# A change to a kernel

A Trainium2 kernel in raw Bass. Each change is traced through the code before it is run; then its result is given, and at the end why.

## The inputs

From the reference program:

~~~python
kernel_name = 'mk_gnn_resnorm_d4_gnn_r32_5a6bf7'
~~~

The reference program's inputs, by name, type and shape:

~~~text
x: float32 [3125, 128]
src: int32 [100000]
dst: int32 [100000]
edge_attr_64: float32 [100000, 64]
edge_type_32: int32 [100000]
edge_type_500: int32 [100000]
L0_gnn_rel_embedding: float32 [500, 128]
L0_gnn_W_e1: float32 [128, 384]
L0_gnn_W_e2: float32 [1, 128]
L1_gnn_Wq: float32 [128, 128]
L1_gnn_bq: float32 [128]
L1_gnn_Wk: float32 [128, 128]
L1_gnn_bk: float32 [128]
L1_gnn_Wv: float32 [128, 128]
L1_gnn_bv: float32 [128]
L1_gnn_We: float32 [64, 128]
L1_gnn_Wskip: float32 [128, 128]
L1_gnn_bskip: float32 [128]
L1_gnn_g1: float32 [128]
L1_gnn_b1: float32 [128]
L1_gnn_g2: float32 [128]
L1_gnn_b2: float32 [128]
L1_gnn_Wf1: float32 [128, 512]
L1_gnn_bf1: float32 [512]
L1_gnn_Wf2: float32 [512, 128]
L1_gnn_bf2: float32 [128]
L2_gnn_W_r: float32 [32, 128, 128]
L2_gnn_Wq_w: float32 [128, 128]
L2_gnn_Wq_b: float32 [128]
L2_gnn_Wk_w: float32 [384, 128]
L2_gnn_Wk_b: float32 [128]
L2_gnn_rule_emb: float32 [100, 128]
L2_gnn_bias: float32 [128]
L2_gnn_ln_gamma: float32 [128]
L2_gnn_ln_beta: float32 [128]
L2_gnn_rule_ids: int32 [4]
L3_gnn_W1_l: float32 [128, 128]
L3_gnn_W1_r: float32 [128, 128]
L3_gnn_att1: float32 [4, 32]
L3_gnn_b1: float32 [128]
L3_gnn_W2_l: float32 [128, 128]
L3_gnn_W2_r: float32 [128, 128]
L3_gnn_att2: float32 [4, 32]
L3_gnn_b2: float32 [128]
~~~

## The kernel

This version passes the check below. Parts that the changes do not touch are left out, as marked.

~~~python
import concourse.bass as bass
from concourse import mybir
from contextlib import ExitStack, contextmanager
F32, BF16 = mybir.dt.float32, mybir.dt.bfloat16
I32, U32, U16, U8 = mybir.dt.int32, mybir.dt.uint32, mybir.dt.uint16, mybir.dt.uint8
ALU = mybir.AluOpType
ACT = mybir.ActivationFunctionType
AX = mybir.AxisListType
ENG = mybir.EngineType
P = 128
N, E, D = 3125, 100000, 128
NT = (N + P - 1) // P
NPAD = NT * P
NLAST = N - (NT - 1) * P
RELS, TYPES = 500, 32
ED = 64
ROWS = 125
ECOL, NCOL = E // ROWS, N // ROWS
ACOL = ECOL + NCOL
ALL = E + N
U = 4
C = 16
HD = 8
G = -(-(ALL // P + NT) // C)
SEQ = G * P
BOTH = 4 * NT
# ... lines 27 to 32 stand in the diff
STEPS = C // U
# ... lines 34 to 38 left out
class Count:
    def __init__(self, sem):
        self.sem, self.n = sem, 0
# ... lines 42 to 44 left out
    def wait(self, eng):
        eng.wait_ge(self.sem, self.n)
    def link(self, eng, ins):
        self.inc(ins)
        self.wait(eng)
class Marks:
    pass
class Step:
# ... lines 53 to 57 left out
    def wait(self, eng):
        eng.wait_ge(self.count.sem, self.i * self.per + (self.count.n + self.k))
    def link(self, eng, ins):
        self.inc(ins)
        self.wait(eng)
    def wait_for(self, eng, k):
        eng.wait_ge(self.count.sem, self.i * self.per + (self.count.n + k))
# ... lines 65 to 72 left out
def gnn_kernel(nc, A, out):
    ctx = ExitStack()
    with ctx:
        nc_dram = lambda name, shape, dt=F32: nc.dram_tensor("scr_" + name, shape, dt, kind="Internal")
# ... lines 77 to 82 stand in the diff
            def rows_moved(self, n):
                return moved[:n]
            def __call__(self, name):
                self.counts.append(Count(self.stack.enter_context(nc.semaphore(name))))
# ... lines 87 to 93 left out
                    def _(sp):
                        for c in self.counts:
                            sp.sem_clear(c.sem)
                self.stack.close()
        d_dst = nc_dram("tab_dst", [NPAD, W0])
        d_kv = nc_dram("tab_kv", [NPAD, 2 * D])
# ... lines 100 to 105 stand in the diff
        ident = sb("ident", [P, P])
# ... lines 107 to 113 left out
        eid_i = sb("eid_i", [P, LIST_COLS], U32)
# ... lines 115 to 119 left out
        sbt = sb("sbt", [1, EG * C + U], I32)
# ... lines 121 to 124 left out
        XT = sb("xt", [P, SEQ])
        FW = sb("fw", [P, SEQ])
# ... lines 127 to 131 left out
        def over(buf, at, shape, dt=F32, parts=P):
# ... lines 133 to 146 left out
        at = Marks()
        def constants():
            sem = Phase()
            s_x, s_p, s_v = sem("c_x"), sem("c_pool"), sem("c_vec")
            with sem.block() as block:
# ... lines 152 to 183 left out
                def _(sp):
                    sp.wait_ge(s_v.sem, 1)
                    s_x.inc(sp.dma_start(X[:, 0:NT - 1, :],
# ... lines 187 to 192 stand in the diff
        SK, SW = over(LAF, 0, [COLS]), over(LAF, COLS, [COLS])
        SBUCKETS = over(LAF, 2 * COLS, [COLS], BF16)
        SJUNK = over(LAF, 2 * COLS + COLS // 2, [COLS], BF16)
        SIGNED = over(LAF, 3 * COLS, [BOTH + 1])
# ... lines 197 to 214 left out
        def records():
            sem = Phase()
            s_l, s_v, s_a, s_pe, s_p = sem("r_l"), sem("r_v"), sem("r_a"), sem("r_pe"), sem("r_p")
            dst, kind, src, rel = (over(FW, i * ECOL, [ECOL], I32, ROWS) for i in range(4))
# ... lines 219 to 226 left out
            with sem.block() as block:
                @block.sync
                def _(sp):
                    for t, name in ((dst, "dst"), (kind, "edge_type_32"), (src, "src"), (rel, "edge_type_500")):
                        s_l.inc(sp.dma_start(t, A[name].rearrange("(p c) -> p c", p=ROWS)), 16)
                @block.gpsimd
                def _(pool):
                    s_p.inc(pool.iota(node, [[1, NCOL]], base=0, channel_multiplier=NCOL))
                    s_p.inc(pool.iota(own, [[64, NCOL]], base=TYPES, channel_multiplier=64 * NCOL))
                    s_p.inc(pool.iota(eid[:, 0:ECOL], [[1, ECOL]], base=0, channel_multiplier=ECOL))
                    s_p.inc(pool.iota(number, [[0, 1]], base=0, channel_multiplier=1, allow_small_or_imprecise_dtypes=True))
                    s_p.inc(pool.iota(ENDS[:, 0:NT], [[64 * P, NT]], base=64 * (P - NIL) - 1, channel_multiplier=0,
                                      allow_small_or_imprecise_dtypes=True))
                    s_p.inc(pool.iota(LEVELS, [[-1, BOTH]], base=0, channel_multiplier=0, allow_small_or_imprecise_dtypes=True))
# ... lines 241 to 285 left out
                def _(act):
                    act.wait_ge(s_v.sem, at.buckets)
                    for d in range(half):
                        if d:
                            act.wait_ge(s_a.sem, d)
                        s_a.inc(act.activation(junk[1], buckets, ACT.Sign, bias=LEVELS[:, d:d + 1],
                                               accum_out=signed[:, d + 1:d + 2]))
                @block.tensor
                def _(pe):
                    pe.wait_ge(s_v.sem, at.counted)
                    add_counts(pe, s_pe, NT)
        def records_by_src():
            sem = Phase()
            s_v, s_pe, s_p = sem("rs_v"), sem("rs_pe"), sem("rs_p")
            with sem.block() as block:
                @block.gpsimd
                def _(pool):
                    s_p.inc(pool.iota(ENDS, [[2 * P, BOTH]], base=2 * P - 1 - NILS, channel_multiplier=0,
                                      allow_small_or_imprecise_dtypes=True))
                @block.vector
                def _(dve):
# ... lines 307 to 311 left out
                    fill_up(dve, s_v, SK, float(NILS), BOTH)
                    s_v.wait(dve)
                    s_v.inc(dve.tensor_scalar(KA, SK, signs[:, 0:1], None, ALU.mult))
                @block.tensor
# ... lines 316 to 322 stand in the diff
            steps = [(k, j) for k in range(1, 18) for j in range(k - 1, -1, -1)]
            last = len(steps) - 1
# ... lines 325 to 342 left out
            with sem.block() as block:
                @block.vector
                def _(dve):
                    for s, (k, j) in enumerate(steps):
# ... lines 347 to 355 left out
                        if s:
                            dve.wait_ge(s_v.sem, at.keys)
# ... lines 358 to 386 left out
                def _(pe):
                    for s in range(len(steps)):
                        if turned(s):
                            for b, t, n in ((bank(s), (KA, KB)[s % 2], key_done[s]), (bank(s) + 2, (WA, WB)[s % 2], word_done[s - 1])):
                                pe.wait_ge(s_v.sem, n)
# ... lines 392 to 398 stand in the diff
            s_v, s_pe, s_p, s_c = sem(tag + "_v"), sem(tag + "_pe"), sem(tag + "_p"), sem(tag + "_c")
            cum, found = over(XT, 6440, [n]), FOUND[:, 0:n]
            tile_no, tiles = over(XT, 6410, [8], F32, Q), over(XT, 6420, [8], F32, Q)
            begun = over(XT, 2048, [8, n], F32, Q)
            flat = over(XT, 5000, [tiles_n], I32, 1)
            rec = over(FW, 0, [tiles_n, 2])
            to = rec.rearrange("p (q b) w -> p w b q", b=8)
            with sem.block() as block:
# ... lines 407 to 412 stand in the diff
                    v.inc(dve.memset(into[:, :], 0))
                    if n == BOTH:
# ... lines 415 to 437 left out
                def _(act):
                    for h in range(2):
                        act.wait_ge(s_pe.sem, h + 3)
                        s_c.inc(act.activation(to[:, 0, h * 4:(h + 1) * 4, :],
                                               PS[:, 6 + h, 0:4 * Q].rearrange("p (b q) -> p b q", b=4), ACT.Copy))
                @block.tensor
                def _(pe):
# ... lines 445 to 449 left out
                    pe.wait_ge(s_v.sem, at.placed)
# ... lines 451 to 458 left out
        def source_list(rec):
# ... lines 460 to 464 left out
            with sem.block() as block:
                @block.vector
                def _(dve):
                    s_v.inc(dve.tensor_copy(keyi, rec[:, :, 0]))
                    s_v.link(dve, dve.tensor_scalar(reli, word, P - 1, None, ALU.bitwise_and))
                    s_v.inc(dve.tensor_scalar(SDST[:, 0:EG * C].bitcast(I32), word, 9, 4095, ALU.logical_shift_right, ALU.bitwise_and))
                    s_v.link(dve, dve.tensor_scalar(keyi, keyi, 2 * P - 1, None, ALU.bitwise_and))
# ... lines 472 to 477 stand in the diff
            kind = over(XT, 0, [G * C], I32)
            pad = over(XT, G * C, [G * C])
            key = rec[:, :, 0]
            word = rec.bitcast(I32)[:, :, 1]
# ... lines 482 to 495 left out
        PLACE = sb("place", [P, 2, 2 * P])
        def turn(tag, src, dst):
# ... lines 498 to 501 left out
            with sem.block() as block:
                @block.vector
                def _(dve):
                    for h in range(2):
                        dve.sem_inc(s_here[h].sem, 1)
                    with dve.Fori(0, G // 4) as i:
                        for h in range(2):
                            dve.wait_ge(s_turned[h].sem, i + 1)
                            dve.tensor_copy(PLACE[:, h, :], src[:, bass.ds((i * 4 + 2 * h) * P, 2 * P)])\
                                .then_inc(s_here[h].sem, 1)
                @block.tensor
                def _(pe):
                    for h in range(2):
                        pe.sem_inc(s_turned[h].sem, 1)
# ... lines 516 to 523 left out
                def _(act):
                    for h in range(2):
                        act.sem_inc(s_copied[h].sem, 1)
                    with act.Fori(0, G // 4) as i:
                        for h in range(2):
# ... lines 529 to 535 stand in the diff
            keyi = over(FW, G * C, [G, C], I32)
            rep = over(TT, 0, [G, C, HD])
            by_group = rec.rearrange("p c g w -> p w g c")
            gc = lambda t: t[:, 0:G * C].rearrange("p (g c) -> p g c", c=C)
            with sem.block() as block:
                @block.vector
                def _(dve):
# ... lines 543 to 558 left out
                    s_v.link(dve, dve.tensor_copy(keyi, by_group[:, 0]))
# ... lines 560 to 565 stand in the diff
            with sem.block() as block:
                @block.tensor
                def _(pe):
                    pe.matmul(PS[:, 2, 0:1], up8[:, :], LAF[:, SEQ - 1:SEQ], start=True, stop=True)
                    pe.matmul(PS[:, 2, 1:2], down8[:, :], LAF[:, 0:1], start=True, stop=True).then_inc(s_pe.sem, 1)
                @block.vector
                def _(dve):
# ... lines 573 to 578 left out
                    s_v.inc(dve.tensor_reduce(whole[:, 1:2], flag[:, 1:SEQ + 1], AX.X, ALU.min))
        WCAT = over(TT, 0, [512])
        BIAS = over(TT, 512, [512], F32, 1)
        XT5 = over(TT, 1024, [5, P])
# ... lines 583 to 589 stand in the diff
            s_here, s_stored = sem(tag + "_here"), sem(tag + "_stored")
            turns, whole = NT // 5, 16 * len(sends)
            qt = QT[:, 0:NT * keep].rearrange("p (t q) -> p t q", q=keep)
            with sem.block() as block:
                @block.tensor
                def _(pe):
                    def turn_tile(j):
                        pe.transpose(PS[:, j % 2, 0:P], FIVE[:, j, :], ident[:, :]).then_inc(s_t.sem, 1)
                    with pe.Fori(0, turns) as i:
                        pe.wait_ge(s_here.sem, i + 1)
                        turn_tile(0)
                        for j in range(5):
# ... lines 602 to 605 left out
                            m = pe.matmul(PS[:, 2 + j, 0:width], XT5[:, j, :], WCAT[:, 0:width], start=True, stop=not bias)
# ... lines 607 to 612 stand in the diff
                    with act.Fori(0, turns) as i:
                        act.wait_ge(s_t.sem, i * 5 + 1)
                        act.activation(FIVE, src[:, bass.ds(i * 5, 5), :], ACT.Copy).then_inc(s_here.sem, 1)
# ... lines 616 to 619 left out
                def _(dve):
                    dve.sem_inc(s_v.sem, 5)
                    dve.sem_inc(s_stored.sem, 5)
                    with dve.Fori(0, turns) as i:
                        for j in range(5):
                            dve.wait_ge(s_pe.sem, i * 5 + j + 1)
                            at = bass.ds(i * 5 + j, 1)
# ... lines 627 to 634 left out
                def _(sp):
                    base = sends[0][0]
                    with sp.Fori(0, turns) as i:
# ... lines 638 to 647 left out
                        for j in range(5):
                            sp.wait_ge(s_st[j].sem, i * whole + whole)
                            sp.sem_inc(s_stored.sem, 1)
        class Norms:
# ... lines 652 to 669 left out
            def roots(self, act):
                for n in self.asked:
                    act.wait_ge(self.s_v.sem, n)
# ... lines 673 to 683 stand in the diff
        ATT = over(FW, 2048, [2, U, P], F32, ED)
        SUM = over(FW, 3072, [2, U, D])
        PROD = over(FW, 4096, [2, U, D])
        VOUT = over(TT, 0, [T, U, D])
# ... lines 688 to 695 left out
        def ask(dve, idx, rows, at):
            return dve.tensor_copy(idx, rows[:, bass.ds(at, U)])
        def gather(pool, idx, table, ring, s_land):
            for j in range(U):
                pool.indirect_dma_start(out=ring[:, j, :], out_offset=None, in_=table,
                                        in_offset=bass.IndirectOffsetOnAxis(ap=idx[:, j:j + 1], axis=0))\
                    .then_inc(s_land.sem, 16)
        def tiles_of(eng, which, table, at, n=C, top=NT - 1):
            _, tiles = nc.values_load_multi_w_load_instructions(
                table[0:1, bass.ds(at, n)], engines=(which,), min_val=0, max_val=top,
                skip_runtime_bounds_check_because="the sort writes tile numbers below NT")
            return tiles
        def scores(tag, kind, table, width, qw):
            mha, rules, gat = kind == "mha", kind == "rules", kind == "gatv2"
            sem = Phase()
            s_done = sem(tag + "_done")
            s_gate, s_gate2 = sem(tag + "_gate"), sem(tag + "_gate2")
            s_land = sem.rows_moved(T)
            s_spill, s_stored = [sem(f"{tag}_spill{k}") for k in range(T)], sem(tag + "_stored")
# ... lines 715 to 722 stand in the diff
            def qps(b):
# ... lines 724 to 726 left out
            with sem.block() as block:
                @block.gpsimd
                def _(pool):
                    with pool.Fori(0, G) as i:
                        for k in range(T):
                            if not mha:
                                pool.wait_ge(s_stored.sem, i * T + k + 1)
# ... lines 734 to 746 stand in the diff
                    for b in range(2):
                        one_hot(dve, OH16[:, b, :, :], dl, b * U).then_inc(s_oh.sem, 1)
                    with dve.Fori(0, G) as i:
                        t = Step(s_v, i, T * ops)
                        for k in range(T):
# ... lines 752 to 754 left out
                            dve.wait_ge(s_land[k].sem, i * landed + (s_land[k].n + landed))
# ... lines 756 to 788 left out
                def _(pe):
# ... lines 790 to 804 left out
                    with pe.Fori(0, G) as i:
                        tiles = tiles_of(pe, ENG.PE, bt, i * C + U)
# ... lines 807 to 813 stand in the diff
                                m.then_inc(s_at.sem, 1)
                            pe.wait_ge(s_ohc.sem, i * T + k + 2)
# ... lines 816 to 826 left out
                def _(act):
                    def copy_one_hots(b):
                        act.activation(OHT[:, b, :, :], turned(b), ACT.Copy).then_inc(s_ohc.sem, 1)
# ... lines 830 to 845 stand in the diff
                        sp.wait_ge(s_spill[k].sem, i * 16 + 16)
                        sp.sem_inc(s_stored.sem, 1)
                    sp.sem_inc(s_stored.sem, T)
                    with sp.Fori(0, G) as i:
                        for k in range(T):
                            if mha:
                                sp.wait_ge(s_v.sem, i * (T * ops) + k * ops + 1)
                            else:
                                sp.wait_ge(s_land[k].sem, i * landed + (s_land[k].n + landed))
                            rows = VOUT[:, k, :, :] if mha else RING[:, k, :, 0:D]
                            sp.dma_start(d_spill[bass.ds(i, 1), :, k * U:(k + 1) * U, :]
                                         .rearrange("g p c d -> (g p) c d"), rows).then_inc(s_spill[k].sem, 16)
# ... lines 858 to 868 left out
        def softmax(tag, flag, whole, divide, scale=1.0):
# ... lines 870 to 874 left out
            with sem.block() as block:
                @block.vector
                def _(dve):
                    v = s_v
                    def ask(what):
                        stages.append((v.n, what))
                        dve.wait_ge(s_pe.sem, len(stages))
# ... lines 882 to 937 left out
                def _(act):
                    act.wait_ge(s_v.sem, at.shifted)
                    act.activation(XT[:, :], XT[:, :], ACT.Exp, scale=scale).then_inc(s_a.sem, 1)
# ... lines 941 to 944 left out
        def aggregate(tag, labels, heads, add, eps=0.0):
            sem = Phase()
            s_v, s_sum = sem(tag + "_v"), sem(tag + "_sum")
            s_land = [sem(f"{tag}_land{k}") for k in range(T)]
            s_end = sem(tag + "_end")
            W = D + heads
            landed = 16
# ... lines 952 to 965 left out
            with sem.block() as block:
                @block.vector
                def _(dve):
                    def build(t, i, k):
                        dve.wait_ge(s_land[k].sem, i * landed + (s_land[k].n + landed))
# ... lines 971 to 979 left out
                    def turn_of(i, last):
# ... lines 981 to 999 left out
                    for k in range(2):
                        build(s_v, 0, k)
                        s_v.wait(dve)
                        dve.sem_inc(s_v.sem, U)
# ... lines 1004 to 1012 left out
                    rows = total[:, :, 0:D]
# ... lines 1014 to 1034 left out
                def _(pool):
                    for k in range(T):
                        distance(pool, hot(k), labels, k * U).then_inc(s_dist.sem, 1)
                    with pool.Fori(1, G) as i:
                        for k in range(T):
                            pool.wait_ge(s_sum.sem, i * T + (k + 1 - T))
                            distance(pool, hot(k), labels, i * C + k * U).then_inc(s_dist.sem, 1)
                @block.scalar
                def _(act):
                    act.sem_inc(s_sq.sem, 1)
# ... lines 1045 to 1056 left out
                def _(sp):
                    def load(i, k):
                        sp.dma_start(VIN[:, k, :, :], d_spill[bass.ds(i, 1), :, k * U:(k + 1) * U, :]
                                     .rearrange("g p c d -> (g p) c d")).then_inc(s_land[k].sem, 16)
# ... lines 1061 to 1066 left out
            for k in range(T):
                s_land[k].n += landed * G
# ... lines 1069 to 1075 stand in the diff
            REL = over(FW, 512, [4, D], F32, ROWS)
# ... lines 1077 to 1080 left out
            with sem.block() as block:
                @block.sync
                def _(sp):
# ... lines 1084 to 1089 stand in the diff
                    for a in range(3):
# ... lines 1091 to 1100 left out
                def _(dve):
# ... lines 1102 to 1111 left out
                    s_v.inc(dve.tensor_copy(WREL[:, D:D + 1], PS[:, 1, 1:2]))
# ... lines 1113 to 1120 stand in the diff
            s_v, s_pe, s_a = sem("l0r_v"), sem("l0r_pe"), sem("l0r_a")
            whole = NT * P
            with sem.block() as block:
                @block.vector
                def _(dve):
                    s_v.inc(dve.tensor_tensor(each, bc(ident[:, :], 1, NT), bc(QT0[:, :, D], 2, P), ALU.mult))
                @block.tensor
                def _(pe):
                    pe.wait_ge(s_v.sem, 1)
# ... lines 1130 to 1135 stand in the diff
                        a, z = b * 512, min(whole, b * 512 + 512)
                        act.wait_ge(s_pe.sem, b + 1)
                        s_a.inc(act.activation(flat(ALPHAS)[:, a:z], PS[:, b, 0:z - a], ACT.Copy))
        def layer0_edges(tag):
# ... lines 1140 to 1149 left out
            s_gate = sem(tag + "_gate")
            s_land = sem.rows_moved(T)
            landed = 16 * U
# ... lines 1153 to 1155 left out
            turned = lambda k: PS[:, 4 + k % 2, 0:256].bitcast(BF16)
# ... lines 1157 to 1167 stand in the diff
                        for j in range(U):
                            ins = dve.tensor_scalar(ONE[:, k, j, :], iota16[:, :], rdl[:, bass.ds(at + j, 1)], None, ALU.is_equal)
# ... lines 1170 to 1174 left out
                    for k in range(T - 1):
                        ask(dve, I1[:, k, :], SDST, k * U).then_inc(s_done.sem, 1)
# ... lines 1177 to 1181 left out
                    dve.sem_inc(s_v.sem, per)
                    s_v.n += per
                    with dve.Fori(0, EG) as i:
                        tiles = tiles_of(dve, ENG.DVE, sbt, i * C, C + U)
                        t = Step(s_v, i, T * per)
                        for k in range(T):
# ... lines 1188 to 1194 left out
                            dve.wait_ge(s_land[k].sem, i * landed + (s_land[k].n + landed))
# ... lines 1196 to 1201 left out
                            ask(dve, I1[:, (k - 1) % T, :], SDST, i * C + (k + 3) * U).then_inc(s_done.sem, 1)
# ... lines 1203 to 1208 left out
                    dve.wait_ge(s_sum.sem, EG * T + 1)
# ... lines 1210 to 1245 left out
                def _(act):
# ... lines 1247 to 1252 left out
                    with act.Fori(0, EG) as i:
                        for k in range(T):
                            act.wait_ge(s_v.sem, i * (T * per) + (base + k * per + 4))
                            act.activation(SC[:, k, 2, :], SC[:, k, 1, :], ACT.Exp, scale=-1.0).then_inc(s_w.sem, 1)
                            act.wait_ge(s_t.sem, i * T + k + 3)
# ... lines 1258 to 1264 stand in the diff
            S, Z = over(TT, 4200, [NT]), over(TT, 4232, [NT])
            own = over(FW, 0, [NT, D])
            with sem.block() as block:
                @block.vector
                def _(dve):
# ... lines 1270 to 1276 left out
                    v.link(dve, dve.tensor_tensor(own, own, ACC[:, :, 0:D], ALU.add))
# ... lines 1278 to 1287 stand in the diff
            with sem.block() as block:
                @block.sync
                def _(sp):
                    for n, w in enumerate(names):
                        s_l.inc(sp.dma_start(WCAT[:, n * D:(n + 1) * D], A["L1_gnn_W" + w][:, :]), 16)
                        s_l.inc(sp.dma_start(BIAS[:, n * D:(n + 1) * D], row_of("L1_gnn_b" + w)), 16)
                    s_l.wait(sp)
                @block.vector
                def _(dve):
# ... lines 1297 to 1303 stand in the diff
            with sem.block() as block:
                @block.sync
                def _(sp):
                    s_l.inc(sp.dma_start(WE, A["L1_gnn_We"][:, :]), 16)
                    s_l.wait(sp)
# ... lines 1309 to 1314 left out
                def _(dve):
                    s_v.link(dve, dve.tensor_scalar(off, dlm[:, 0:G * C].rearrange("p (g c) -> p g c", c=C),
                                                    NEG, -BIG, ALU.is_ge, ALU.mult))
                    s_v.inc(dve.tensor_tensor(LA[:, :, :, :], LA[:, :, :, :], bc(off, 3, HD), ALU.add))
# ... lines 1319 to 1343 left out
                def _(dve):
                    dve.wait_ge(s_l.sem, 128)
                    norms.norm(dve, H, over(FW, 0, [NT, D]), RWS[:, 0, :], RWS[:, 1, :])
                @block.scalar
                def _(act):
                    norms.roots(act)
# ... lines 1350 to 1354 left out
            with sem.block() as block:
                @block.gpsimd
                def _(pool):
                    pool.sem_inc(s_t.sem, 1)
                    with pool.Fori(0, NT // 5) as i:
                        pool.wait_ge(s_t.sem, i * 5 + 1)
                        pool.tensor_copy(hin, H[:, bass.ds(i * 5, 5), :]).then_inc(s_here.sem, 1)
                @block.tensor
                def _(pe):
# ... lines 1364 to 1370 left out
                    pe.sem_inc(s_add.sem, 1)
# ... lines 1372 to 1383 left out
                def _(act):
                    with act.Fori(0, NT // 5) as i:
                        for j in range(5):
                            act.wait_ge(s_up.sem, i * 5 + j + 1)
                            for c in range(4):
                                act.activation(gT[:, j, c, :], PS[:, 1 + j, c * P:(c + 1) * P], ACT.Gelu, bias=BF1[:, c:c + 1])\
                                   .then_inc(s_g.sem, 1)
                @block.vector
                def _(dve):
# ... lines 1393 to 1395 left out
                    with dve.Fori(0, NT // 5) as i:
                        turned(i, 0)
                        for j in range(5):
# ... lines 1399 to 1401 left out
                            at = bass.ds(i * 5 + j, 1)
                            dve.tensor_tensor(HID[:, at, :], H[:, at, :], PS[:, 6:7, 0:D], ALU.add).then_inc(s_add.sem, 1)
# ... lines 1404 to 1408 left out
                def _(dve):
                    norms.norm(dve, HID, over(FW, 0, [NT, D]), RWS[:, 2, :], RWS[:, 3, :])
                    s_v.link(dve, dve.tensor_tensor(X[:, :, :], X[:, :, :], HID, ALU.add))
                    norms.norm(dve, X[:, :, :], over(FW, 0, [NT, D]))
                @block.scalar
                def _(act):
                    norms.roots(act)
        def layer2():
# ... lines 1417 to 1424 left out
            RID = over(FW, 660, [1], U32, 4)
# ... lines 1426 to 1430 left out
            with sem.block() as block:
# ... lines 1432 to 1442 left out
                def _(pool):
                    pool.wait_ge(s_id.sem, 16)
                    pool.indirect_dma_start(out=RULE, out_offset=None, in_=A["L2_gnn_rule_emb"][:, :],
                                            in_offset=bass.IndirectOffsetOnAxis(ap=RID, axis=0)).then_inc(s_r.sem, 16)
                    s_r.n += 16
                    s_r.wait(pool)
# ... lines 1449 to 1484 left out
            with sem.block() as block:
                @block.gpsimd
                def _(pool):
                    with pool.Fori(0, NT) as i:
                        pool.wait_ge(s_t.sem, i + 1)
                        pool.tensor_copy(xin, X[:, bass.ds(i, 1), :]).then_inc(s_here.sem, 1)
                @block.tensor
                def _(pe):
                    pe.sem_inc(s_t.sem, 1)
# ... lines 1494 to 1501 left out
                def copies(eng, copy, h):
                    eng.sem_inc(s_c[h].sem, 2)
                    with eng.Fori(0, NT) as i:
                        if h == 1:
                            eng.wait_ge(s_t.sem, i + 2)
                            copy(xT, PS[:, 4, 0:P]).then_inc(s_tc.sem, 1)
                        for n in range(h, 8, 2):
                            m = n // 4
                            eng.wait_ge(s_stored.sem, i * 2 + m + 1)
                            eng.wait_ge(s_pe.sem, i * 8 + n + 1)
                            copy(stages[m][:, n % 4, :], PS[:, n % 2 + 2 * (n // 2 % 2), :]).then_inc(s_c[h].sem, 1)
                @block.vector
                def _(dve):
                    copies(dve, dve.tensor_copy, 0)
                @block.scalar
                def _(act):
                    copies(act, lambda o, i: act.activation(o, i, ACT.Copy), 1)
                @block.sync
                def _(sp):
                    sp.sem_inc(s_stored.sem, 2)
                    with sp.Fori(0, NT) as i:
# ... lines 1523 to 1527 left out
                        for m in range(2):
                            sp.wait_ge(s_st[m].sem, i * 16 + 16)
                            sp.sem_inc(s_stored.sem, 1)
# ... lines 1531 to 1540 left out
                def _(dve):
                    al = ALPHA.rearrange("p (g c) -> p g c", c=C)
                    s_v.link(dve, dve.tensor_reduce(al, LA[:, :, :, 0:4], AX.X, ALU.add))
                    s_v.inc(dve.tensor_scalar(al, al, 0.25, None, ALU.mult))
# ... lines 1545 to 1551 left out
                def _(sp):
                    for n, w in enumerate(("bias", "ln_gamma", "ln_beta")):
                        s_l.inc(sp.dma_start(ROW2[:, n, :], rows_of("L2_gnn_" + w)), 16)
                @block.vector
                def _(dve):
                    dve.wait_ge(s_l.sem, 48)
                    s_v.link(dve, dve.tensor_tensor(H, H, bc(ROW2[:, 0, :], 1, NT), ALU.add))
                    norms.norm(dve, H, over(FW, 0, [NT, D]), ROW2[:, 1, :], ROW2[:, 2, :])
                    s_v.link(dve, dve.tensor_scalar(H, H, 0.0, None, ALU.max))
                    s_v.link(dve, dve.tensor_tensor(X[:, :, :], X[:, :, :], H, ALU.add))
                    norms.norm(dve, X[:, :, :], over(FW, 0, [NT, D]))
                @block.scalar
                def _(act):
                    norms.roots(act)
        def gatv2(n, src, final):
# ... lines 1567 to 1571 left out
                def _(sp):
                    s_l.inc(sp.dma_start(WCAT[:, 0:D], A[f"L3_gnn_W{n}_r"][:, :]), 16)
                    s_l.inc(sp.dma_start(WCAT[:, D:2 * D], A[f"L3_gnn_W{n}_l"][:, :]), 16)
                    s_l.inc(sp.dma_start(ATTW, A[f"L3_gnn_att{n}"].rearrange("h c -> (h c)").rearrange("(a m) -> a m", a=1)
                                         .to_broadcast([P, D])), 16)
                    s_l.wait(sp)
# ... lines 1578 to 1588 left out
            with sem.block() as block:
                @block.sync
                def _(sp):
                    s_l.inc(sp.dma_start(ROW1, rows_of(f"L3_gnn_b{n}")), 16)
                    s_l.wait(sp)
                    if final:
                        sp.wait_ge(s_v.sem, at.final)
# ... lines 1596 to 1611 left out
                def _(act):
                    norms.roots(act)
        constants()
        records()
# ... lines 1616 to 1629 stand in the diff
        turn("dt", TT, LAF)
# ... lines 1631 to 1650 left out
~~~

## The check

Each version is built for the chip and then run in the instruction-level simulator with its race detector on. The run must end, and the outputs must be finite and agree with the reference within bounds. A version can fail by a data race, a semaphore race, a deadlock, NaN or inf, wrong values, a read of memory that it has not written, or a refusal by the build. The simulator fills memory that was never written with NaN and refuses most reads of bytes that still belong to an earlier tile.

## Change 1, to the kernel above

~~~diff
--- before.py
+++ after.py
@@ -27,6 +27,7 @@
 EG = -(-((E + (P - 1) * BOTH) // P) // C)
 LIST_COLS = max(EG, G) * C + C
 NIL = 4095
+SLOTS = 20
 NILS = 32767
 BIG = 1.0e30
 NEG = 256.0
@@ -77,6 +78,10 @@
         def sb(name, shape, dt=F32):
             return ctx.enter_context(nc.sbuf_tensor("sb_" + name, shape, dt))
         moved = [Count(ctx.enter_context(nc.semaphore(f"rows_moved{k}"))) for k in range(5)]
+        attr_gate = Count(ctx.enter_context(nc.semaphore("attr_gate")))
+        attr_here = [Count(ctx.enter_context(nc.semaphore(f"attr_here{n}"))) for n in range(SLOTS + 1)]
+        attr_kept = [Count(ctx.enter_context(nc.semaphore(f"attr_kept{n}"))) for n in range(SLOTS + 1)]
+        attr_index = Count(ctx.enter_context(nc.semaphore("attr_index")))
         class Phase:
             def __init__(self):
                 self.stack, self.counts = ExitStack(), []
@@ -100,6 +105,7 @@
         d_xl = nc_dram("tab_xl", [NPAD, D])
         d_msg = nc_dram("tab_msg", [NPAD * TYPES, 2 * D])
         d_spill = nc_dram("spill", [G, P, C, D])
+        d_attr = nc_dram("attr", [G, P, C, ED])
         X = sb("x", [P, NT, D])
         ACC = sb("acc", [P, NT, W0])
         QT = sb("qt", [P, NT * LQ])
@@ -187,6 +193,7 @@
                                          A["x"][0:(NT - 1) * P, :].rearrange("(t p) d -> p t d", p=P)), 16)
                     s_x.inc(sp.dma_start(X[0:NLAST, NT - 1, :], A["x"][(NT - 1) * P:N, :]), 16)
                     s_x.wait(sp)
+        T = STEPS
         LAF = LA[:, :, :, :].rearrange("p g c h -> p (g c h)")
         KA, KB = over(TT, 0, [COLS]), over(TT, COLS, [COLS])
         WA, WB = over(TT, 2 * COLS, [COLS]), over(TT, 3 * COLS, [COLS])
@@ -316,7 +323,7 @@
                 def _(pe):
                     pe.wait_ge(s_v.sem, 2)
                     add_counts(pe, s_pe, BOTH)
-        def sort(tag, counts):
+        def sort(tag, counts, attrs=(0, 0)):
             sem = Phase()
             s_v, s_a, s_pe, s_count = sem(tag + "_v"), sem(tag + "_a"), sem(tag + "_pe"), sem(tag + "_count")
             mask = [over(TT, 4 * COLS + h * (COLS // 4), [COLS // 2], U16) for h in range(2)]
@@ -392,7 +399,13 @@
                                 for c in range(8):
                                     m = pe.transpose(psum(b)[:, c * P:(c + 1) * P], t[:, c * P:(c + 1) * P], ident[:, :])
                                 s_pe.inc(m)
-        def place(tag, n, tiles_n, into):
+                @block.gpsimd
+                def _(pool):
+                    fetch_attrs(pool, attrs)
+                @block.sync
+                def _(sp):
+                    store_attrs(sp, attrs)
+        def place(tag, n, tiles_n, into, attrs=(0, 0)):
             Q = tiles_n // 8
             assert Q * 8 == tiles_n
             sem = Phase()
@@ -407,6 +420,7 @@
                 @block.gpsimd
                 def _(pool):
                     s_p.inc(pool.iota(tile_no, [[1, 8]], base=0, channel_multiplier=8, allow_small_or_imprecise_dtypes=True))
+                    fetch_attrs(pool, attrs)
                 @block.vector
                 def _(dve):
                     v = s_v
@@ -472,6 +486,29 @@
                     s_v.inc(dve.tensor_copy(rdl[:, 0:EG * C], reli))
                     s_v.inc(dve.tensor_copy(sdl[:, 0:EG * C], keyi))
         LIST = over(KEPT, 0, [C, G, 4], I32)
+        ATTRS = over(LAF, 0, [SLOTS + 1, U, ED])
+        ATTR_ROWS = over(LAF, (SLOTS + 1) * U * ED, [U], I32)
+        def attr_rows(pool, rows, slot):
+            for j in range(U):
+                pool.indirect_dma_start(out=ATTRS[:, slot, j, :], out_offset=None, in_=A["edge_attr_64"][:, :],
+                                        in_offset=bass.IndirectOffsetOnAxis(ap=rows(j).bitcast(U32), axis=0))\
+                    .then_inc(attr_here[slot].sem, 16)
+        def fetch_attrs(pool, span):
+            for s in range(*span):
+                g, k, slot = s // (T - 1), s % (T - 1), s % SLOTS
+                if s >= SLOTS:
+                    pool.wait_ge(attr_kept[slot].sem, 16 * (s // SLOTS))
+                pool.sem_inc(attr_gate.sem, 1)
+                attr_rows(pool, lambda j: LIST[:, k * U + j, g, 2:3], slot)
+        def store_attrs(sp, span):
+            for s in range(*span):
+                g, k, slot = s // (T - 1), s % (T - 1), s % SLOTS
+                sp.wait_ge(attr_here[slot].sem, 16 * U * (s // SLOTS + 1))
+                sp.dma_start(d_attr[g, :, k * U:(k + 1) * U, :], ATTRS[:, slot, :, :]).then_inc(attr_kept[slot].sem, 16)
+        def attr_kept_all(eng):
+            for n in range(SLOTS):
+                eng.wait_ge(attr_kept[n].sem, 16 * len(range(n, (T - 1) * G, SLOTS)))
+            eng.wait_ge(attr_kept[SLOTS].sem, 16 * G + 16)
         def target_list(rec):
             sem = Phase()
             s_v = sem("tl_v")
@@ -529,7 +566,7 @@
                             act.wait_ge(s_turned[h].sem, i + 2)
                             act.activation(dst[:, bass.ds((i * 4 + 2 * h) * P, 2 * P)], PS[:, h, 0:2 * P], ACT.Copy)\
                                .then_inc(s_copied[h].sem, 1)
-        def keys(tag, rec, shift, first):
+        def keys(tag, rec, shift, first, attrs=(0, 0), stores=(0, 0)):
             sem = Phase()
             s_v = sem(tag + "_v")
             keyf, tmp = over(FW, 0, [G, C]), over(FW, 2 * G * C, [G, C])
@@ -560,6 +597,14 @@
                     if shift:
                         s_v.link(dve, dve.tensor_scalar(keyi, keyi, shift, None, ALU.logical_shift_right))
                     s_v.inc(dve.tensor_copy(rep, bc(keyi, 3, HD)))
+                @block.gpsimd
+                def _(pool):
+                    fetch_attrs(pool, attrs)
+                @block.sync
+                def _(sp):
+                    store_attrs(sp, stores)
+                    if first:
+                        attr_kept_all(sp)
         def flags(tag, flag, whole):
             sem = Phase()
             s_v, s_pe = sem(tag + "_v"), sem(tag + "_pe")
@@ -583,7 +628,7 @@
         FIVE = over(TT, 1664, [5, P])
         STAGE = over(FW, 0, [5, 512])
         HID = over(LAF, 0, [NT, D])
-        def project(tag, src, width, keep, adds, sends, bias=True):
+        def project(tag, src, width, keep, adds, sends, bias=True, attrs=(0, 0)):
             sem = Phase()
             s_t, s_pe, s_a, s_v = sem(tag + "_t"), sem(tag + "_pe"), sem(tag + "_a"), sem(tag + "_v")
             s_st = [sem(f"{tag}_st{j}") for j in range(5)]
@@ -607,6 +652,9 @@
                             if bias:
                                 m = pe.matmul(PS[:, 2 + j, 0:width], ones[0:1, :], BIAS[:, 0:width], start=False, stop=True)
                             m.then_inc(s_pe.sem, 1)
+                @block.gpsimd
+                def _(pool):
+                    fetch_attrs(pool, attrs)
                 @block.scalar
                 def _(act):
                     act.sem_inc(s_t.sem, 1)
@@ -673,11 +721,9 @@
                     act.activation(self.var, self.var, ACT.Sqrt).then_inc(self.s_a.sem, 1)
         row_of = lambda name: A[name].rearrange("(a n) -> a n", a=1)
         rows_of = lambda name: row_of(name).to_broadcast([P, D])
-        T = STEPS
         RING = over(XT, 0, [T, U, 2 * D])
         RING2 = over(XT, T * U * 2 * D, [T, U, ED])
         IDX = over(XT, T * U * (2 * D + ED), [T, U], U32)
-        IDX2 = over(XT, T * U * (2 * D + ED + 1), [T, U], U32)
         OH = over(FW, 0, [2, U, P])
         OH16 = over(FW, 0, [2, U, P], BF16)
         OHT = over(FW, 1024, [2, U, P])
@@ -715,8 +761,8 @@
             s_oh, s_ohT, s_ohc, s_q = (sem(tag + x) for x in ("_oh", "_ohT", "_ohc", "_q"))
             s_v, s_at, s_atc, s_e = sem(tag + "_v"), sem(tag + "_at"), sem(tag + "_atc"), sem(tag + "_e")
             qt = QT[:, 0:NT * qw].rearrange("p (t q) -> p t q", q=qw)
-            gathers = 2 if mha else 1
-            landed = 16 * U * gathers
+            landed = 16 * U
+            s_attr = [sem(f"{tag}_attr{k}") for k in range(T)]
             ops = {"mha": 3, "rules": 6, "gatv2": 3}[kind]
             def turned(b):
                 return PS[:, b, 0:U * P // 2].bitcast(BF16).rearrange("p (a d) -> p a d", d=P)
@@ -734,13 +780,9 @@
                             pool.wait_ge(s_done.sem, i * T + k + 1)
                             pool.sem_inc(s_gate.sem, 1)
                             gather(pool, IDX[:, k, :], table[:, :], RING[:, k, :, 0:width], s_land[k])
-                            if mha:
-                                gather(pool, IDX2[:, k, :], A["edge_attr_64"][:, :], RING2[:, k, :, :], s_land[k])
                 @block.vector
                 def _(dve):
                     def ask_step(k, at):
-                        if mha:
-                            ask(dve, IDX2[:, k, :], eid_i, at)
                         ask(dve, IDX[:, k, :], prj_i if rules else src_i, at).then_inc(s_done.sem, 1)
                     for k in range(T):
                         ask_step(k, k * U)
@@ -807,7 +849,7 @@
                         for k in range(T):
                             b = k % 2
                             if mha:
-                                pe.wait_ge(s_land[k].sem, i * landed + (s_land[k].n + landed))
+                                pe.wait_ge(s_attr[k].sem, i * 16 + 16)
                                 pe.sem_inc(s_gate2.sem, 1)
                                 for j in range(U):
                                     m = pe.transpose(PS[0:ED, 6 + b, j * P:(j + 1) * P], RING2[:, k, j, :], ident[:, :])
@@ -830,16 +872,27 @@
                     for b in range(2):
                         act.wait_ge(s_ohT.sem, b + 1)
                         copy_one_hots(b)
-                    with act.Fori(0, G) as i:
+                    def attrs(i, k):
+                        act.dma_start(RING2[:, k, :, :], d_attr[bass.ds(i, 1), :, k * U:(k + 1) * U, :]
+                                      .rearrange("g p c d -> (g p) c d")).then_inc(s_attr[k].sem, 16)
+                    def turn_of(i, last):
                         for k in range(T):
                             b = k % 2
                             if mha:
                                 act.wait_ge(s_at.sem, i * T + k + 1)
+                                if not last:
+                                    attrs(i + 1, k)
                                 act.activation(ATT[:, b, :, :].rearrange("p a d -> p (a d)"), PS[0:ED, 6 + b, :], ACT.Copy)\
                                    .then_inc(s_atc.sem, 1)
                             act.wait_ge(s_ohT.sem, i * T + k + 3)
                             act.wait_ge(s_q.sem, i * T + k + 1)
                             copy_one_hots(b)
+                    if mha:
+                        for k in range(T):
+                            attrs(0, k)
+                    with act.Fori(0, G - 1) as i:
+                        turn_of(i, False)
+                    turn_of(G - 1, True)
                 @block.sync
                 def _(sp):
                     def stored(i, k):
@@ -1069,7 +1122,7 @@
         QT0 = QT[:, 0:NT * (D + 1)].rearrange("p (t q) -> p t q", q=D + 1)
         RELS = over(FW, 5200, [4, W0], F32, ROWS)
         ALPHAS = over(TT, 2400, [NT, P])
-        def layer0_tables():
+        def layer0_tables(attrs, more):
             W1 = over(FW, 0, [3, D])
             W1T = over(XT, 0, [3, D])
             w2 = over(FW, 400, [1])
@@ -1084,6 +1137,9 @@
                     s_l.inc(sp.dma_start(W1, A["L0_gnn_W_e1"].rearrange("d (a f) -> d a f", a=3)), 16)
                     s_l.inc(sp.dma_start(w2, A["L0_gnn_W_e2"].rearrange("a d -> d a")), 16)
                     s_l.inc(sp.dma_start(REL, A["L0_gnn_rel_embedding"].rearrange("(t p) d -> p t d", p=ROWS)), 16)
+                @block.gpsimd
+                def _(pool):
+                    fetch_attrs(pool, attrs)
                 @block.tensor
                 def _(pe):
                     pe.wait_ge(s_l.sem, 48)
@@ -1113,8 +1169,8 @@
                     s_v.inc(dve.tensor_copy(RELT, PS[:, 2, :].rearrange("p (r n) -> p r n", r=4)[:, :, 0:ROWS]))
                     dve.wait_ge(s_pe.sem, 2)
                     s_v.inc(dve.tensor_copy(RELS[:, :, 0:D + 1], PS[0:ROWS, 3:7, 0:D + 1]))
-            project("l0p", X, 2 * D + 3, D + 1, None, [(D + 1, 2 * D + 3, d_dst)])
-        def source_rows():
+            project("l0p", X, 2 * D + 3, D + 1, None, [(D + 1, 2 * D + 3, d_dst)], attrs=more)
+        def source_rows(attrs, stores):
             each = over(XT, 0, [NT, P])
             flat = lambda t: t.rearrange("p t n -> p (t n)")
             sem = Phase()
@@ -1130,6 +1186,12 @@
                     for b in range(-(-whole // 512)):
                         a, z = b * 512, min(whole, b * 512 + 512)
                         s_pe.inc(pe.matmul(PS[:, b, 0:z - a], ones[:, :], flat(each)[:, a:z], start=True, stop=True))
+                @block.gpsimd
+                def _(pool):
+                    fetch_attrs(pool, attrs)
+                @block.sync
+                def _(sp):
+                    store_attrs(sp, stores)
                 @block.scalar
                 def _(act):
                     for b in range(-(-whole // 512)):
@@ -1157,11 +1219,28 @@
             with sem.block() as block:
                 @block.gpsimd
                 def _(pool):
-                    with pool.Fori(0, EG) as i:
+                    def rows(i):
                         for k in range(T):
                             pool.wait_ge(s_done.sem, i * T + k + 1)
                             pool.sem_inc(s_gate.sem, 1)
                             gather(pool, I1[:, k, :], d_dst[:, :], RA[:, k, :, :], s_land[k])
+                    pool.sem_inc(attr_kept[SLOTS].sem, 16)
+                    with pool.Fori(0, G) as i:
+                        rows(i)
+                        pool.wait_ge(attr_kept[SLOTS].sem, i * 16 + 16)
+                        pool.tensor_copy(ATTR_ROWS, LIST[:, C - U:C, bass.ds(i, 1), 2].rearrange("p c g -> p (c g)"))\
+                            .then_inc(attr_index.sem, 1)
+                        pool.wait_ge(attr_index.sem, i + 1)
+                        pool.sem_inc(attr_gate.sem, 1)
+                        attr_rows(pool, lambda j: ATTR_ROWS[:, j:j + 1], SLOTS)
+                    with pool.Fori(G, EG) as i:
+                        rows(i)
+                @block.sync
+                def _(sp):
+                    with sp.Fori(0, G) as i:
+                        sp.wait_ge(attr_here[SLOTS].sem, i * (16 * U) + 16 * U)
+                        sp.dma_start(d_attr[bass.ds(i, 1), :, C - U:C, :].rearrange("g p c d -> (g p) c d"),
+                                     ATTRS[:, SLOTS, :, :]).then_inc(attr_kept[SLOTS].sem, 16)
                 @block.vector
                 def _(dve):
                     def rel_one_hots(k, at):
@@ -1258,7 +1337,7 @@
                             copy_one_hots((k + 2) % T)
             for k in range(T):
                 s_land[k].n += landed * EG
-        def layer0_nodes():
+        def layer0_nodes(attrs):
             sem = Phase()
             s_v, s_a = sem("l0f_v"), sem("l0f_a")
             norms = Norms(s_v, s_a)
@@ -1278,10 +1357,16 @@
                     v.link(dve, dve.tensor_tensor(own, own, bc(Z, 2, D), ALU.mult))
                     v.link(dve, dve.tensor_tensor(X[:, :, :], X[:, :, :], own, ALU.add))
                     norms.norm(dve, X[:, :, :], own)
+                @block.gpsimd
+                def _(pool):
+                    fetch_attrs(pool, attrs)
+                @block.sync
+                def _(sp):
+                    store_attrs(sp, attrs)
                 @block.scalar
                 def _(act):
                     norms.roots(act)
-        def layer1_tables():
+        def layer1_tables(attrs):
             sem = Phase()
             s_l, s_v = sem("l1w_l"), sem("l1w_v")
             names = ("q", "k", "v", "skip")
@@ -1297,7 +1382,7 @@
                     dve.wait_ge(s_l.sem, 128)
                     s_v.inc(dve.tensor_scalar(WCAT[:, 0:D], WCAT[:, 0:D], 0.25, None, ALU.mult))
                     s_v.inc(dve.tensor_scalar(BIAS[:, 0:D], BIAS[:, 0:D], 0.25, None, ALU.mult))
-            project("l1p", X, 4 * D, D, (3 * D, 4 * D), [(D, 3 * D, d_kv)])
+            project("l1p", X, 4 * D, D, (3 * D, 4 * D), [(D, 3 * D, d_kv)], attrs=attrs)
         def layer1():
             sem = Phase()
             s_l = sem("l1e_l")
@@ -1616,14 +1701,14 @@
         sort("ds", True)
         target_list(place("dp", NT, G * C, bt))
         records_by_src()
-        sort("ss", False)
-        source_list(place("sp", BOTH, EG * C, sbt))
-        layer0_tables()
-        source_rows()
+        sort("ss", False, (0, 108))
+        source_list(place("sp", BOTH, EG * C, sbt, (108, 110)))
+        layer0_tables((110, 112), (112, 124))
+        source_rows((124, 126), (108, 126))
         layer0_edges("l0")
-        layer0_nodes()
-        layer1_tables()
-        keys("kk", LIST, 0, True)
+        layer0_nodes((126, 133))
+        layer1_tables((133, 152))
+        keys("kk", LIST, 0, True, (152, 156), (133, 156))
         turn("kt", TT, LAF)
         flags("kf", cK, whole_k)
         keys("dk", LIST, 6, False)
~~~

### Trace

1. The hunks, in order.
- `SLOTS = 20`.
- Permanent semaphores `attr_gate`, `attr_here[21]`, `attr_kept[21]`, `attr_index`: 1+21+21+1 = 44.
- DRAM `d_attr [G,P,C,ED]`.
- `T = STEPS` moves earlier.
- `sort` gains Pool and SP bodies; `place` gains a Pool fetch.
- `ATTRS` and `ATTR_ROWS` lie over `LAF`, with helper functions.
- `keys` gains fetch, store and a final wait; `project` gains a Pool fetch.
- `IDX2` is removed.
- `scores` has `landed = 16 * U`, new `s_attr[k]`, no second gather, PE waits on `s_attr`, and ACT issues loads with its last trip peeled.
- `layer0_tables`, `source_rows`, `layer0_nodes` and `layer1_tables` get spans.
- `layer0_edges` gets tail fetches in slot 20.
- The calls pass the spans.

2. Constants. NT = 25; ALL//P + NT = 805+25 = 830, so G = 52; T = 4. EG: 112700//128 = 880, /16 = 55. Python steps number 3·52 = 156, matching the last span end. `LAF` has 52·16·8 = 6656 words. `ATTRS` takes 21·4·64 = 5376 words and `ATTR_ROWS` 4 more, ending at 5380. It fits and no SBUF is added.

3. Do the spans cover every step once? Fetches: 0-108, 108-110, 110-112, 112-124, 124-126, 126-133, 133-152, 152-156. Stores: 0-108, 108-126, 126-133, 133-156. Both run gapless from 0 to 156.

4. Can the pool wait for a store that comes in a later phase? The wait is `attr_kept[slot] >= 16 * (s // SLOTS)`.
- s=20 needs 16 from store 0, in the same phase on SP.
- s=108, slot 8, needs 80: stores 8,28,48,68,88, all in sort.
- s=120, slot 0, needs 96: stores 0..100, six of them, in sort. s=123 needs 103's store, and 125 needs 105's.
- s=127 needs 107's; s=128 needs 108's, stored in `source_rows`. s=132 needs 112's, also there.
- s=140 needs 112 on slot 0: store 120, in `source_rows`. s=146 needs 126's, in `layer0_nodes`; s=151 needs 131's, there too.
- s=152 needs 132's (nodes); s=153 needs 133's, which SP stores inside the same `keys`, and SP's own wait on `attr_here[13] >= 64*7` was fed in `layer1_tables`.
No cycle.

5. Can different increments satisfy `attr_here[slot] >= 16*U*(s//SLOTS+1)`? Four gathers share it, but the wait takes their whole total, 64 per generation. The next generation begins only after `attr_kept`, which follows the store, which follows the previous `attr_here`. The Trainium skill's DMA page warns about partial counts of two in-flight transfers; here the full sum of everything in flight is awaited. Each `attr_kept[slot]` has one store in flight.

6. Slot 20. Pool adds 16 first, then trip 0 waits `i*16+16` = 16, copies rows, waits `attr_index` 1, gathers. SP trip 0 waits 64, stores, giving 32. Trip 1 needs 32. Trip 51 needs 832, and the end is 848 = `16 * G + 16`. Overwriting `ATTR_ROWS` at trip i follows store i-1, hence gather i-1 complete. The index copy and its reader are separated by a semaphore wait. The skill's rule table says a DMA semaphore should be 0 at first DMA use; this one is at 16. That remains a slight doubt, since the Trainium skill does not name a consequence for a whole multiple of 16.

7. `attr_kept_all`: slots 0..15 expect 8 stores, 16..19 expect 7; 16·8+4·7 = 156. It is reached once, since only `kk` passes `first` as True among the printed calls. It precedes `turn("kt", TT, LAF)`, which rewrites `LAF`, and also the later scores loads of `d_attr`.

8. Who else owns `LAF` between sort `ss` and `keys` `kk`? Printed owners: `SK`, `SW`, `SBUCKETS`, `SJUNK`, `SIGNED`, `HID`. `KA` is made from `SK` in `records_by_src`, before the sort; counting of buckets goes with `sort("ds", True)`, not `ss`. `HID` is used in layer 1. Printed pieces of `place` use XT, FW and FOUND. Hidden lines of sort, place, `layer0_edges` and `Norms` could touch `LAF`; not shown, so not guessed.

9. Are the indices alive and correct? `LIST` is written by target_list before these spans and is read by `keys("kk", LIST, 0, True)` afterwards, so the buffer lives throughout. Column `k*U+j`, group g matches the old flat column `i*C + k*U + j`. Field 2 being the edge id, and pads being inside 100000 rows, rest on omitted lines. `LIST[:, k*U+j, g, 2:3]` is [P,1], and bitcast I32 to U32 keeps size. The lambda's k and g are used at once. `"p c g -> p (c g)"` has g = 1, so the merge has the c stride.

10. `scores`, mha. ACT issues `attrs(0,k)` for k=0..3; `s_attr[k]` becomes 16, and PE at i=0 waits 16. PE transposes four blocks and the last increments `s_at`. ACT waits `i*T+k+1`, then loads trip i+1 over `RING2[:, k]`. The TensorE page says matmuls complete in program order, so all four reads are over. At i=50 it loads trip 51; the peeled turn loads none. PE's last wait is 51·16+16 = 832, delivered. ACT is not blocked beforehand by something only its load could release: trip i+1 is issued in the step where trip i is copied.

11. `s_land`. Only the RING gathers, 4·16 = 64 per step, now increment it in mha, and the DVE wait uses `landed` = 64. The closing `n` advance is in omitted lines but the sister code adds `landed * G`. PE no longer waits on `s_land`; it reads only `RING2` there in the printed lines. `IDX` is still guarded by `s_done` and the DVE's landing wait. Removed `IDX2` has no printed reader left.

12. ACT peel for the other kinds: Fori 0..50 plus literal 51 gives the same waits, with `s_ohT` at 51·4+k+3. Nothing is lost. The k-parity banks are unchanged.

13. Edge pool loop: Fori(0,52) then Fori(52,55) keeps `rows(i)` counts `i*T+k+1`. The SP loop waits only for gathers that Pool issues before its next wait on `attr_kept[SLOTS]`, so no circular wait arises with `s_done`.

14. Operand rules. Indirect gathers go from Pool, plain DMAs from SP and ACT, the Pool copy is SBUF to SBUF, and no PSUM is touched by either. d_attr rectangles for k=0..2 and the tail 12:16 are disjoint, and together cover all C=16 before scores reads them. Semaphores: 44 plus 5 plus a phase's couple of dozen, under the 256 on the core, of which some are reserved.

15. Weighing. No printed line yields a fault. The riskiest new access is the ACT reload of `RING2[:, k]`, closed by `act.wait_ge(s_at.sem, i * T + k + 1)`; next is `ATTRS` over `LAF`, closed at its end by `attr_kept_all(sp)` but depending inside on hidden users. Should something break, an unseen `LAF` user would make a data race first. The forecast is a pass.

Verdict before the run: it passes the check (chance of passing: 77 in 100).

### Result

The version passed the check. It also gave the right result on a Trainium2 chip.

## Why change 1 passed

A near version failed with a data race:

~~~text
RaceCondition: Single-core race (core 0)
WRITE(sb_la) without proper synchronization with prior op READ(sb_la) that updates attr_kept0 to 128, but this WRITE only waited on attr_kept0 >= 112. The prior op is SDMA packets on HWDGE queue of SP (qSPDynamicHW) engines 0,1,2,3,4,5,6,7,8,9,10,11,12,13,14,15 (#259 on engine 0).
Prior Instruction I-9281 :  SP DMACopy wait:S[attr_here0]>=512 out=[dt.float32@scr_attr_set+6029824:[[1024, 128], [1, 256]]] in=[dt.float32@sb_la_set:[[6656, 128], [1, 256]]] queue=qSPDynamicHW mode=Copy oob_is_err=True cce_op=AluOpType.bypass single_packet=False ant_dge_precooked=True  update:S[attr_kept0]+=16
[cut]
~~~

From that version to this one:

~~~diff
--- before.py
+++ after.py
@@ -604,4 +604,6 @@
                 def _(sp):
                     store_attrs(sp, stores)
+                    if first:
+                        attr_kept_all(sp)
         def flags(tag, flag, whole):
             sem = Phase()
@@ -754,5 +756,5 @@
             sem = Phase()
             s_done = sem(tag + "_done")
-            s_gate = sem(tag + "_gate")
+            s_gate, s_gate2 = sem(tag + "_gate"), sem(tag + "_gate2")
             s_land = sem.rows_moved(T)
             s_spill, s_stored = [sem(f"{tag}_spill{k}") for k in range(T)], sem(tag + "_stored")
@@ -849,4 +851,5 @@
                             if mha:
                                 pe.wait_ge(s_attr[k].sem, i * 16 + 16)
+                                pe.sem_inc(s_gate2.sem, 1)
                                 for j in range(U):
                                     m = pe.transpose(PS[0:ED, 6 + b, j * P:(j + 1) * P], RING2[:, k, j, :], ident[:, :])
@@ -886,5 +889,4 @@
                             copy_one_hots(b)
                     if mha:
-                        attr_kept_all(act)
                         for k in range(T):
                             attrs(0, k)
~~~

The weakest place is the reuse of `LAF`. `ATTRS` lies over it, and `turn("kt", TT, LAF)` rewrites it directly after `keys("kk", LIST, 0, True)`. `store_attrs` issues its DMAs on SP and waits only for `attr_here`, never for its own last stores. Under `if first:`, `attr_kept_all(sp)` holds SP inside the block until slots 0 to 15 reach 128, slots 16 to 19 reach 112 and slot 20 reaches 848.

The near version waited through `attr_kept_all(act)` in `scores`, after that rewrite. Its message fits s = 140: slot 0, `attr_here0` >= 64·8 = 512, and offset 46·131072 + 512 = 6029824 for g = 46, k = 2. That store lifts `attr_kept0` to 128. The WRITE had seen only 112, the value the fetch of s = 140 needs in `fetch_attrs`. The writer is cut from the message; it is likely the ACT copy in `turn("kt", TT, LAF)`.

The deciding rule comes from the message and the DMA skill page: the full completion count orders a later access after a DMA, and a smaller count does not. The late wait did protect the `d_attr` loads, but not `LAF`. The near version was not run on a chip as far as shown.

The trace in hindsight. The forecast was right. Step 7 decided it: it counts 16·8 + 4·7 = 156 stores and places `attr_kept_all` before `turn("kt", TT, LAF)` and before the `d_attr` loads. Steps 4 and 5 close slot reuse. Step 8 left hidden users of `LAF` open, and step 9 left field 2 and the pad rows to omitted lines; the race detector and the value check settle both for this version. Step 6 doubted the first DMA use of `attr_kept[SLOTS]` at 16; the right result on the chip shows no harm in that run.

To carry over. When DMAs are spread over several phases and staged in a borrowed buffer, find the first later writer of that buffer and check that a wait for every slot's full final count stands before it; a wait placed before the first read of the DMA's destination can come too late for the source.
